# A change to a kernel

A Trainium2 kernel in raw Bass. Each change is traced through the code before it is run; then its result is given, and at the end why.

## The inputs

From the reference program:

~~~python
kernel_name = 'mk_conv_seq_d2_conv_nhwc256_r4_bc0e19'
~~~

The reference program's inputs, by name, type and shape:

~~~text
x: float32 [16, 56, 56, 64]
L0_conv_gamma: float32 [64]
L0_conv_beta: float32 [64]
L1_conv_n1_g: float32 [64]
L1_conv_n1_b: float32 [64]
L1_conv_n2_g: float32 [64]
L1_conv_n2_b: float32 [64]
L1_conv_w1: float32 [2, 8, 8, 8]
L1_conv_b1: float32 [2, 8, 8]
L1_conv_w2: float32 [2, 8, 8, 8]
L1_conv_b2: float32 [2, 8, 8]
L1_conv_mw1: float32 [64, 256]
L1_conv_mb1: float32 [256]
L1_conv_mw2: float32 [256, 64]
L1_conv_mb2: float32 [64]
~~~

## The kernel

This version passes the check below. Parts that the changes do not touch are left out, as marked.

~~~python
from contextlib import ExitStack
import numpy as np
import concourse.bass as bass
from concourse import mybir
F32 = mybir.dt.float32
F32R = mybir.dt.float32r
I32 = mybir.dt.int32
ALU = mybir.AluOpType
ACT = mybir.ActivationFunctionType
AX_X = mybir.AxisListType.X
B, H, W, C = 16, 56, 56, 64
N_TOK = B * H * W
NB = 8
BS = C // NB
HID = 4 * C
KF = H // 2 + 1
PAIRS = B // 2
ROWS = 2 * H
FREE = W * C
WP = W // 2
CH = C // 2
KR = 2 * KF
KHP = (KF + 1) // 2
SPEC = KF * KF
EPS_COV, EPS_LN, LAM = 1e-3, 1e-5, 0.01
HH = HID // 2
RSQRT_GUESS = 1597463007.0
SLICES = 7
SW = W // SLICES
S1, S2, L1, L2, INVW, TR, B_CHUNKS = 0, 8, 16, 24, 32, 40, 56
A_CHUNKS, C_CHUNKS = 14, 42
RING_A, RING_B, RING_C = 2, 4, 2
C_ACT, C_DVE = 28, 14
def first(i):
    return isinstance(i, int) and i == 0
def last_pair(i):
    return isinstance(i, int) and i == PAIRS - 1
def tr_at(k):
    return TR + k if k < 4 else TR + 4 + 2 * (k - 4)
def fin_at(k):
    return TR + 5 + 2 * k if k < 4 else TR + 8 + k
L1_DVE = (4, 6)
B_READERS = [("act",)] * B_CHUNKS
for _k in range(8):
    B_READERS[L2 + _k] = ("dve",)
    B_READERS[tr_at(_k)] = ("act", "dve")
    B_READERS[fin_at(_k)] = ("dve",)
for _k in L1_DVE:
    B_READERS[L1 + _k] = ("dve",)
def b_done(who, k):
    return sum(who in readers for readers in B_READERS[:k + 1])
B_ACT, B_DVE = (b_done(who, B_CHUNKS - 1) for who in ("act", "dve"))
X_BESIDE = {1: [[0], [], [1], []], 2: [[2], [], [3], []], 3: [[4], [5], [6], []]}
def lo_done(s):
    return 1 if s == 0 else 2 * s
def out_done(s):
    return C_DVE if s == SLICES - 1 else 2 * s + 3
def c_reader(k):
    if k == 0:
        return "dve", lo_done(0)
    s, j = (k - 1) // 6, (k - 1) % 6
    if j < 4:
        return "act", 4 * s + j + 1
    if j == 4 and s < SLICES - 1:
        return "dve", lo_done(s + 1)
    return "dve", out_done(s)
CONST_COLS = {"f1": 2 * KR, "f2": 4 * KF, "invw": 2 * 224, "invh": ROWS, "mask1": 128, "mask2": 128,
              "below": C, "minus": C, "ident": 128}
PARAM_COLS = {"w1": 256, "w2": 256, "mw1": HID, "mw2": 2 * 128, "beta": C, "g1": C, "b1": C, "mb2": C,
              "fb2": 256, "gamma": 1, "g2": 1, "b2": 1, "fb1": 2, "mb1": 2}
def offsets(cols):
    at, out = 0, {}
    for name, n in cols.items():
        out[name] = (at, at + n)
        at += n
    return out, at
def build(nc, x, consts, params, out):
    c_at, c_n = offsets(CONST_COLS)
    p_at, p_n = offsets(PARAM_COLS)
    x_v = x.rearrange("(t b) h w c -> t (b h) (w c)", b=2)
    out_v = out.rearrange("(t b) h w c -> t (b h) (w c)", b=2)
    with ExitStack() as ctx:
        def sb(name, shape, dtype=F32):
            return ctx.enter_context(nc.sbuf_tensor(name, shape, dtype))
        def sem(name):
            return ctx.enter_context(nc.semaphore(name))
        cst = sb("cst", [128, c_n])
        prm = sb("prm", [128, p_n])
        def cc(name, rows=128):
            return cst[0:rows, c_at[name][0]:c_at[name][1]]
        def pp(name, rows=128):
            return prm[0:rows, p_at[name][0]:p_at[name][1]]
        ident = cc("ident")
        wy = sb("wy", [128, 128])
        w1s = sb("w1s", [128, 256])
# ... lines 96 to 101 left out
        CW = 130
        xin = sb("xin", [ROWS, FREE])
        ybuf = sb("ybuf", [ROWS, FREE])
        hbuf = sb("hbuf", [ROWS, WP * CW])
        rbuf = sb("rbuf", [ROWS, WP * CW])
        fbuf = sb("fbuf", [ROWS, FREE])
        n2 = sb("n2", [ROWS, FREE])
        xT = sb("xT", [128, WP * ROWS])
        u_r = sb("u_r", [128, CH * 2 * KR])
        p_y = sb("p_y", [128, KHP * 256])
        o_g = sb("o_g", [128, FREE])
        n2T = sb("n2T", [128, 2, 4 * ROWS], F32R)
        hid = sb("hid", [HH, 2, 2, 4 * ROWS])
        oslice = sb("oslice", [ROWS, 2, SW * C])
        layer2 = sb("layer2", [2 * KR, L2_BUFS, 512])
        over = sb("over", [2 * KR, L2_BUFS, 512])
        under = sb("under", [2 * KR, L2_BUFS, 512])
        neg_lam = sb("neg_lam", [128, 1])
        stats = sb("stats", [ROWS, W, 6])
        small = sb("small", [ROWS, 10, W])
        psum = ctx.enter_context(nc.psum_tensor("psum", [128, 8, 512], F32))
        s_cst, s_prm, s_x = sem("s_cst"), sem("s_prm"), [sem(f"s_x{j}") for j in range(4)]
        s_ones, s_pilot, s_pilot_sb = sem("s_ones"), sem("s_pilot"), sem("s_pilot_sb")
        s_cent, s_gram = sem("s_cent"), sem("s_gram")
        s_first, s_cent_part = [sem(f"s_first{q}") for q in range(4)], sem("s_cent_part")
        s_dve, s_pe = sem("s_dve"), sem("s_pe")
# ... lines 128 to 145 left out
        DV_WEIGHTS = 7
        DV_MEAN = DV_WEIGHTS + 11
        DV_COV = DV_MEAN + 1
        DV_DIAG = DV_COV + 4 * (C - 1) - 1 + 3
        DV_W = DV_DIAG + 1 + 3 * 3 + 2
        DV_WY = DV_W + 2
        DV_ALL = DV_WY + 1
        PE_MEAN, PE_HB = 3, 4
# ... lines 154 to 161 left out
        h0_step, h0_half = sem("h0_step"), sem("h0_half")
        shrunk, y_ready = sem("shrunk"), sem("y_ready")
        n1_ready, h_ready, r_ready = sem("n1_ready"), sem("h_ready"), sem("r_ready")
        n2_ready, f_biased, hi_ready = sem("n2_ready"), sem("f_biased"), sem("hi_ready")
        stored = [sem("stored0"), sem("stored1")]
        ring_a = [psum[:, j, :] for j in range(RING_A)]
        ring_b = [psum[:, RING_A + j, :] for j in range(RING_B)]
        ring_c = [psum[:, RING_A + RING_B + j, :] for j in range(RING_C)]
        u_v = u_r[0:ROWS, :].rearrange("p (m j) -> p m j", j=CH)
        r_v = u_r[:, 0:W * 64].rearrange("p (w m) -> p w m", m=64)
        p_v = p_y[:, 0:2 * 2 * SPEC].rearrange("p (b h k w) -> p b h k w", b=2, h=2, k=KF)
        o_v = o_g[:, 0:2 * 2 * SPEC].rearrange("p (h k s w) -> p h s k w", h=2, s=2, k=KF)
        y_v = p_y[:].rearrange("p (k m) -> p k m", m=256)
        h_nat = hbuf[:, 0:FREE]
        r_nat = rbuf[:, 0:FREE]
        h_w = h_nat.rearrange("p (m j) -> p m j", j=CH)
        def quarter(q, cols):
            return slice(q * WP // 4 * cols, (q + 1) * WP // 4 * cols)
        def bc(ap2, n):
            return ap2.unsqueeze(2).broadcast_to((ROWS, n, C))
        def row(name, n):
            return pp(name, ROWS).unsqueeze(1).broadcast_to((ROWS, n, C))
        def layer_1_parts(k):
            part, half, b = k // 4, k // 2 % 2, k % 2
            a, z = L1_PARTS[part]
            t = ring_b[k % RING_B][:, 0:(z - a) * KF]
            return [(o_v[C * b:C * b + C, half, s, a:z, :], t[C * s:C * s + C, :].rearrange("p (k w) -> p k w", w=KF),
                     pp("fb1")[C * s:C * s + C, half:half + 1]) for s in range(2)]
        def turn_copy(copy, v, k):
            w0, n = TURN_WP[k]
            t = ring_b[tr_at(k) % RING_B][64 * v:64 * v + KR, 0:n * 128].rearrange("p (w b c) -> p b w c", b=2, c=C)
            g = o_g[:].rearrange("p (w v c) -> p w v c", v=2, c=C)
            for b in range(2):
                last = copy(g[C * b:C * b + KR, w0:w0 + n, v, :], t[:, b])
            return last
        with nc.Block() as block:
            @block.sync
            def _(sp):
                def load_for_covariance():
                    for q in range(4):
                        sp.dma_start(xin[:, quarter(q, 2 * C)], x_v[0][:, quarter(q, 2 * C)]).then_inc(s_first[q], 16)
# ... lines 203 to 210 left out
                def load(p):
                    src = x_v[p] if isinstance(p, int) else x_v[bass.ds(p, 1)].rearrange("o p f -> (o p) f")
                    sp.dma_start(xin[:], src).then_inc(x_in, 16)
                def store(p, s):
                    sp.wait_ge(c_dve, p * C_DVE + out_done(s))
                    o = out_v[p] if isinstance(p, int) else out_v[bass.ds(p, 1)].rearrange("o p f -> (o p) f")
                    sp.dma_start(o[:, s * SW * C:(s + 1) * SW * C], oslice[:, s % 2, :]).then_inc(stored[s % 2], 16)
# ... lines 218 to 233 left out
                sp.wait_ge(stored[1], 16 * 3 * PAIRS)
            @block.gpsimd
            def _(pool):
                nc.gpsimd.memset(pilot_w[:], 1.0 / ROWS).then_inc(s_ones, 1)
                for t in cent:
                    nc.gpsimd.memset(t[:].rearrange("p (w k) -> p w k", k=CW)[:, :, 2 * C:CW], 1.0).then_inc(s_ones, 1)
                nc.gpsimd.memset(neg_lam[:], -LAM).then_inc(s_ones, 1)
                nc.gpsimd.memset(wy[:], 0.0).then_inc(s_ones, 1)
                nc.gpsimd.memset(o_g[:], 0.0).then_inc(s_ones, 1)
                nc.gpsimd.memset(u_r[:], 0.0).then_inc(s_ones, 1)
                h3, y3, r3, f3 = (t.rearrange("p (w c) -> p w c", c=C) for t in (h_nat, ybuf[:], r_nat, fbuf[:]))
                def bias_h(i):
                    for k in range(1 if first(i) else 2):
                        h = h3[:, k * WP:(k + 1) * WP]
                        pool.wait_ge(n1_ready, i * 2 + k + (1 if first(i) else 0))
                        nc.gpsimd.tensor_tensor(h, h, row("b1", WP), ALU.add).then_inc(h_ready, 1)
                def residual(i):
                    if not isinstance(i, int) or i > 0:
                        pool.wait_ge(b_dve, i * B_DVE)
                    pool.wait_ge(h_ready, i * 2 + 1)
                    nc.gpsimd.tensor_tensor(r3, h3, y3, ALU.add).then_inc(r_ready, 1)
                def bias_f(i):
                    if last_pair(i):
                        for k in range(2):
                            pool.wait_ge(n2_ready, 2 * i + k + 1)
                            f = f3[:, k * WP:(k + 1) * WP]
                            nc.gpsimd.tensor_tensor(f, f, row("mb2", WP), ALU.add).then_inc(f_biased, 1)
                    else:
                        pool.wait_ge(n2_ready, 2 * i + 2)
                        nc.gpsimd.tensor_tensor(f3, f3, row("mb2", W), ALU.add).then_inc(f_biased, 1)
                def shrunk_sum(i):
                    for c in range(8):
                        half, k = c // 4, c % 4
                        n = L2_KP[k] * 128
                        pool.wait_ge(shrunk, i * 8 + c + 1)
                        yk = y_v[0:2 * KR, 4 * k:4 * k + L2_KP[k], :].rearrange("p k (m h j) -> p h k m j", h=2, j=CH)[:, half]
                        a, b = (m[:, c % L2_BUFS, 0:n].rearrange("p (k m j) -> p k m j", m=4, j=CH) for m in (over, under))
                        nc.gpsimd.tensor_tensor(yk, a, b, ALU.subtract).then_inc(y_ready, 1)
                pool.wait_ge(s_prm, 16)
                bias_h(0)
                pool.wait_ge(h0_half, 1)
                residual(0)
                shrunk_sum(0)
                bias_h(1)
                with pool.Fori(1, PAIRS - 1) as i:
                    residual(i)
                    bias_f(i - 1)
# ... lines 281 to 287 left out
            def _(dve):
                def rsqrt_newton(r, v, t, link):
                    link(nc.vector.tensor_scalar(r.bitcast(I32), v.bitcast(I32), -0.5, RSQRT_GUESS, ALU.mult, ALU.add))
                    for _ in range(3):
                        link(nc.vector.tensor_tensor(t, r, r, ALU.mult))
                        link(nc.vector.scalar_tensor_tensor(t, v, -0.5, t, ALU.mult, ALU.mult))
                        link(nc.vector.scalar_tensor_tensor(r, t, 1.5, r, ALU.add, ALU.mult))
                def covariance_and_factor():
                    count = [0]
                    def link(ins, wait=True):
                        ins.then_inc(s_dve, 1)
                        count[0] += 1
                        if wait:
                            dve.wait_ge(s_dve, count[0])
                    dve.wait_ge(s_pilot, 1)
                    nc.vector.tensor_copy(pilot[:], pil).then_inc(s_pilot_sb, 1)
                    dve.wait_ge(s_pilot_sb, 1)
                    dve.wait_ge(s_ones, 3)
                    def centred(t, cols_out, cols_in):
                        n = (cols_in.stop - cols_in.start) // (2 * C)
                        return nc.vector.tensor_tensor(
                            cent[t % 2][:, cols_out].rearrange("p (w k) -> p w k", k=CW)[:, :, 0:2 * C].rearrange("p w (t c) -> p w t c", t=2),
                            xbuf[t % 4][:, cols_in].rearrange("p (w t c) -> p w t c", t=2, c=C),
                            pilot[0:ROWS, :].unsqueeze(1).unsqueeze(1).broadcast_to((ROWS, n, 2, C)),
                            ALU.subtract)
                    def centre(t):
                        dve.wait_ge(s_x[t % 4], 16 * (t // 4) + (0 if t % 4 == 0 else 16))
                        if t >= 2:
                            dve.wait_ge(s_gram, t - 1)
                        centred(t, slice(0, WP * CW), slice(0, FREE)).then_inc(s_cent, 1)
                    for q in range(4):
                        if q > 0:
# ... lines 320 to 379 left out
                    dve.wait_ge(s_pe, PE_HB + C - 1 + 1)
                    dve.wait_ge(s_ones, MEMSETS)
                    link(nc.vector.tensor_copy(wy[0:C, 0:C], wt_ps))
                    link(nc.vector.tensor_copy(wy[C:2 * C, C:2 * C], wt_ps))
# ... lines 384 to 387 left out
                LN_LINKS = 17
                def stat_w(src, ws):
                    for w in ws:
                        last = nc.vector.bn_stats(stats[:, w, :], src[:, w * C:(w + 1) * C])
                    return last
                def mean_rstd(i, ln, half=None):
                    count = [1]
                    ws = slice(0, W) if half is None else slice(WP * half, WP * half + WP)
                    def link(ins):
                        ins.then_inc(ln_step[ln], 1)
                        count[0] += 1
                        return count[0]
                    def need(n):
                        dve.wait_ge(ln_step[ln], i * LN_LINKS + n + (LN_LINKS if half == 1 else 0))
                    need(1)
                    me, ve, mo, vo = (stats[:, ws, j] for j in (1, 2, 4, 5))
# ... lines 404 to 415 left out
                def norm_count(i, ln, n):
                    return i * (4 if ln == 0 else 2) + n
                def half_w(t, k):
                    return t[:, k * WP * C:(k + 1) * WP * C].rearrange("p (w c) -> p w c", c=C)
                def subtract_mean(src, dst, ln, k):
                    nc.vector.tensor_tensor(half_w(dst, k), half_w(src, k), bc(small[:, 5 * ln, k * WP:(k + 1) * WP], WP),
                                            ALU.subtract).then_inc(norm_step[ln], 1)
                def multiply_rstd(dst, i, ln, k):
                    dve.wait_ge(norm_step[ln], norm_count(i, ln, 2 * k + 1 if ln == 0 else k + 1))
                    return nc.vector.tensor_tensor(half_w(dst, k), half_w(dst, k),
                                                   bc(small[:, 5 * ln + 3, k * WP:(k + 1) * WP], WP), ALU.mult)
                def ln1_stats(i, parts):
                    dve.wait_ge(a_dve, (i + 1) * 7)
                    for q in parts:
                        last = stat_w(ybuf, range(7 * q, 7 * q + 7))
                        if q == 7:
                            last.then_inc(ln_step[0], 1)
                def ln1_subtract(i, k):
                    subtract_mean(ybuf, h_nat, 0, k)
                def ln1_rstd(i, k):
                    multiply_rstd(h_nat, i, 0, k).then_inc(norm_step[0], 1)
                def ln1_gain(i, k):
                    dve.wait_ge(norm_step[0], norm_count(i, 0, 2 * k + 2))
                    return nc.vector.tensor_tensor(half_w(h_nat, k), half_w(h_nat, k), row("g1", WP), ALU.mult)
                def ln1_last(i, k):
                    ln1_gain(i, k).then_inc(n1_ready, 1)
                def ln2(i):
                    mean_rstd(i, 1)
                    for k in range(2):
                        subtract_mean(fbuf, n2, 1, k)
                        multiply_rstd(n2, i, 1, k).then_inc(n2_ready, 1)
                def ev_whiten(i, ks):
                    if not isinstance(i, int) or i > 0:
                        dve.wait_ge(r_ready, i)
                    for k in ks:
                        dve.wait_ge(pe_a, i * A_CHUNKS + 7 + k + 1)
                        nc.vector.tensor_tensor(
                            ybuf[:, k * 512:(k + 1) * 512].rearrange("p (w c) -> p w c", c=C),
                            ring_a[(k + 7) % RING_A][0:ROWS, :].rearrange("p (w c) -> p w c", c=C),
                            row("beta", 8), ALU.add).then_inc(a_dve, 1)
                def ev_layer_1(i):
                    for k in L1_DVE:
                        dve.wait_ge(pe_b, i * B_CHUNKS + L1 + k + 1)
                        for dst, src, bias in layer_1_parts(k):
                            last = nc.vector.tensor_scalar(dst, src, bias, 0.0, ALU.add, ALU.max)
                        last.then_inc(b_dve, 1)
                def ev_layer_2(i, half, ks):
                    for k in ks:
                        c = 4 * half + k
                        dve.wait_ge(pe_b, i * B_CHUNKS + L2 + c + 1)
                        if c >= L2_BUFS or not isinstance(i, int) or i > 0:
                            dve.wait_ge(shrunk, i * 8 + c - L2_BUFS + 1)
                        n = L2_KP[k] * 128
                        nc.vector.tensor_tensor(
                            layer2[:, c % L2_BUFS, 0:n].rearrange("p (k m) -> p k m", m=128),
                            ring_b[c % RING_B][0:2 * KR, 0:n].rearrange("p (k m) -> p k m", m=128),
                            pp("fb2", 2 * KR)[:, 128 * half:128 * half + 128].unsqueeze(1).broadcast_to((2 * KR, n // 128, 128)),
                            ALU.add).then_inc(b_dve, 1)
                def ev_rest(i, s):
                    k = 0 if s == 0 else 5 + 6 * (s - 1)
                    dve.wait_ge(pe_c, i * C_CHUNKS + k + 1)
                    for v in range(2):
                        dve.wait_ge(hi_ready, i * 2 * SLICES + 2 * s + v + 1)
                        last = nc.vector.tensor_tensor(n2T[C * (1 - v):C * (1 - v) + C, v, :],
                                                       ring_c[k % RING_C][C * v:C * v + C, 0:4 * ROWS],
                                                       n2T[C * v:C * v + C, v, :].bitcast(F32), ALU.subtract)
                    last.then_inc(c_dve, 1)
                def ev_mlp(i, s):
# ... lines 484 to 494 left out
                def ev_turn(i, ks):
                    for k in ks:
                        dve.wait_ge(pe_b, i * B_CHUNKS + tr_at(k) + 1)
                        turn_copy(nc.vector.tensor_copy, 1, k).then_inc(b_dve, 1)
                def ev_inv_h(i, k):
                    if k == 0:
                        dve.wait_ge(r_ready, i + 1)
                    if k % 4 == 0 and not first(i):
                        dve.wait_ge(c_dve, (i - 1) * C_DVE + (out_done(3) if k == 0 else C_DVE))
                    at = fin_at(k)
                    dve.wait_ge(pe_b, i * B_CHUNKS + at + 1)
                    nc.vector.tensor_tensor(fbuf[:, k * 7 * C:(k + 1) * 7 * C], ring_b[at % RING_B][0:ROWS, 0:7 * C],
                                            r_nat[:, k * 7 * C:(k + 1) * 7 * C], ALU.add).then_inc(b_dve, 1)
                def ln2_stats(i, k):
                    dve.wait_ge(b_dve, i * B_DVE + b_done("dve", fin_at(k)))
                    last = stat_w(fbuf, range(7 * k, 7 * k + 7))
                    if k == 7 or k == 3 and last_pair(i):
                        last.then_inc(ln_step[1], 1)
                def step(i, ahead, behind):
                    def slice_(s, before, after):
                        before()
                        if behind and s < SLICES - 1:
                            ev_rest(i - 1, s + 1)
                        after()
                        if behind:
                            ev_mlp(i - 1, s)
                    def next_(what, *args):
                        if ahead:
                            what(i + 1, *args)
                    if behind:
                        for k in range(1, 8):
                            ln2_stats(i - 1, k)
                        ln2(i - 1)
                    next_(ev_whiten, [0, 1])
                    ev_layer_1(i)
                    if behind:
                        ev_rest(i - 1, 0)
                    slice_(0, lambda: next_(ev_whiten, [2, 3, 4, 5]), lambda: next_(ev_whiten, [6]))
                    slice_(1, lambda: (ev_layer_2(i, 0, [0, 1]), next_(ln1_stats, [0]), ev_layer_2(i, 0, [2])),
                           lambda: (ev_layer_2(i, 0, [3]), next_(ln1_stats, [1])))
                    slice_(2, lambda: (next_(ln1_stats, [2]), ev_layer_2(i, 1, [0]), next_(ln1_stats, [3]),
                                       ev_layer_2(i, 1, [1, 2])),
                           lambda: (ev_layer_2(i, 1, [3]), next_(ln1_stats, [4])))
                    slice_(3, lambda: (next_(ln1_stats, [5, 6, 7]), next_(mean_rstd, 0)), lambda: next_(ln1_subtract, 0))
                    slice_(4, lambda: (next_(ln1_rstd, 0), next_(ln1_last, 0)), lambda: next_(ln1_subtract, 1))
                    slice_(5, lambda: (next_(ln1_rstd, 1), ev_turn(i, [0, 1, 2])),
                           lambda: (ev_turn(i, [3]), next_(ln1_last, 1)))
                    def end_of_filter(ks):
                        for k in ks:
                            ev_turn(i, [4 + k])
                            ev_inv_h(i, k)
                            if not ahead and k > 0:
                                ln2_stats(i, k - 1)
                                if k == 3:
                                    ln2_stats(i, 3)
                    slice_(6, lambda: end_of_filter([0, 1, 2]), lambda: end_of_filter([3]))
                    if ahead:
                        ev_inv_h(i, 4)
                        ln2_stats(i, 0)
                        for k in range(5, 8):
                            ev_inv_h(i, k)
# ... lines 556 to 602 left out
            def _(pe):
                def covariance():
                    pe.wait_ge(s_ones, 1)
                    pe.wait_ge(s_first[0], 16)
                    nc.tensor.matmul(pil, pilot_w[:], xin[:, 0:C], start=True, stop=True).then_inc(s_pilot, 1)
                    def gram_tile(j, count, first_tile):
                        for w in range(WP):
# ... lines 610 to 622 left out
                    pe.wait_ge(s_dve, DV_WEIGHTS + 3)
                    nc.tensor.matmul(row_ps, gtmp[:, C:C + 1], ident[0:C, 0:C], start=True, stop=True).then_inc(s_pe, 1)
                    pe.wait_ge(s_dve, DV_WEIGHTS + 4)
                    nc.tensor.matmul(outer_ps, rowd[:, 0:C], rowd[:, 0:C], start=True, stop=True).then_inc(s_pe, 1)
                    pe.wait_ge(s_dve, DV_WEIGHTS + 6)
                    nc.tensor.matmul(mcol_ps, rowd[:, 2 * C:4 * C], ident[0:1, 0:1], start=True, stop=True).then_inc(s_pe, 1)
                    pe.wait_ge(s_prm, 16)
                    pe.wait_ge(s_dve, DV_MEAN)
# ... lines 631 to 634 left out
                def factor():
# ... lines 636 to 648 left out
                    pe.wait_ge(s_dve, DV_W)
                    nc.tensor.transpose(wt_ps, ediag[:], ident[0:C, 0:C]).then_inc(s_pe, 1)
                def free_b(i, k):
                    j = k - RING_B
                    if j < 0:
                        if isinstance(i, int) and i == 0:
                            return ring_b[k % RING_B]
                        i, j = i - 1, j + B_CHUNKS
                    if "act" in B_READERS[j]:
                        pe.wait_ge(b_act, i * B_ACT + b_done("act", j))
                    if "dve" in B_READERS[j]:
                        pe.wait_ge(b_dve, i * B_DVE + b_done("dve", j))
                    return ring_b[k % RING_B]
# ... lines 662 to 689 left out
                def whiten(i, ks):
                    pe.wait_ge(a_act, i * 7 + 7)
                    for k in ks:
# ... lines 693 to 695 left out
                        for j in range(4):
                            w = 4 * k + j
                            last = nc.tensor.matmul(t[0:ROWS, j * 128:(j + 1) * 128], xT[:, w * ROWS:(w + 1) * ROWS],
                                                    wy[:], start=True, stop=True)
                        last.then_inc(pe_a, 1)
                def dft_h(i):
                    pe.wait_ge(h_ready, i * 2 + 1)
                    if isinstance(i, int) and i == 0:
                        pe.wait_ge(h0_half, 1)
                    for k in range(8):
                        t = free_b(i, S1 + k)
                        for j in range(4):
                            last = nc.tensor.matmul(t[0:ROWS, j * 2 * KR:(j + 1) * 2 * KR], h_w[:, :, 4 * k + j],
                                                    cc("f1", ROWS), start=True, stop=True)
                        last.then_inc(pe_b, 1)
                def dft_w(i):
                    pe.wait_ge(b_act, i * B_ACT + b_done("act", S2 - 1))
                    for k in range(8):
                        t = free_b(i, S2 + k)
                        for j in range(min(4, KF - 4 * k)):
                            last = nc.tensor.matmul(t[:, j * 4 * KF:(j + 1) * 4 * KF], u_r[0:ROWS, (4 * k + j) * 128:(4 * k + j + 1) * 128],
                                                    cc("f2", ROWS), start=True, stop=True)
                        last.then_inc(pe_b, 1)
                def layer_1(i):
                    for k in range(8):
                        part, half, b = k // 4, k // 2 % 2, k % 2
                        pe.wait_ge(b_act, i * B_ACT + b_done("act", S2 + 3 if part == 0 else L1 - 1))
                        t = free_b(i, L1 + k)
                        a, z = L1_PARTS[part]
                        nc.tensor.matmul(t[:, 0:(z - a) * KF], w1s[:, 128 * half:128 * half + 128],
                                         p_v[:, b, half, a:z, :].rearrange("p k w -> p (k w)"),
                                         start=True, stop=True).then_inc(pe_b, 1)
                def layer_2(i, half, k):
                    if half == 0 and k == 0:
                        pe.wait_ge(b_act, i * B_ACT + b_done("act", L2 - 1))
                        pe.wait_ge(b_dve, i * B_DVE + b_done("dve", L2 - 1))
                    t = free_b(i, L2 + 4 * half + k)
                    for j in range(L2_KP[k]):
                        kh = 2 * (4 * k + j)
                        last = nc.tensor.matmul(t[0:2 * KR, j * 128:j * 128 + 128],
                                                o_g[:, (half * KF + kh) * KR:(half * KF + kh + 2) * KR],
                                                w2s[:, 128 * half:128 * half + 128], start=True, stop=True)
                    last.then_inc(pe_b, 1)
                def inverse(r, n):
                    table = cc("invw", n * KR)[:, 224 * r:224 * r + 224]
                    return table if n == 2 else table.rearrange("p (w m) -> p w m", m=4)[:, :, 0:2]
                def inv_w(i, ks):
                    for k in ks:
                        pe.wait_ge(y_ready, i * 8 + 4 + k // 2 + 1)
                        t = free_b(i, INVW + k)
                        for j in range(min(2, KHP - 2 * k)):
                            kp = 2 * k + j
                            n = min(2, KF - 2 * kp)
                            for r in range(2):
                                last = nc.tensor.matmul(t[:, j * 224:j * 224 + n * 112],
                                                        y_v[0:n * KR, kp, 128 * r:128 * r + 128],
                                                        inverse(r, n), start=(r == 0), stop=(r == 1))
                        last.then_inc(pe_b, 1)
                def turn(i, ks):
                    pe.wait_ge(b_act, i * B_ACT + b_done("act", TR - 1))
                    for k in ks:
                        t = free_b(i, tr_at(k))
                        w0, n = TURN_WP[k]
                        for j in range(n):
                            last = nc.tensor.transpose(t[:, j * 128:j * 128 + 128],
                                                       u_r[:, (w0 + j) * 128:(w0 + j + 1) * 128], ident)
                        last.then_inc(pe_b, 1)
                def inv_h(i, k):
                    pe.wait_ge(b_act, i * B_ACT + b_done("act", tr_at(k)))
                    pe.wait_ge(b_dve, i * B_DVE + b_done("dve", tr_at(k)))
                    t = free_b(i, fin_at(k))
                    nc.tensor.matmul(t[0:ROWS, 0:7 * C], cc("invh", GR), o_g[0:GR, k * 7 * C:(k + 1) * 7 * C],
                                     start=True, stop=True).then_inc(pe_b, 1)
                def transpose_n(i, s):
                    k = 0 if s == 0 else 5 + 6 * (s - 1)
# ... lines 771 to 775 left out
                    for j in range(4):
                        w = 4 * s + j
                        last = nc.tensor.transpose(t[:, j * ROWS:(j + 1) * ROWS], n2[:, w * 128:w * 128 + 128],
                                                   ident[0:ROWS, 0:ROWS])
                    last.then_inc(pe_c, 1)
                def mlp(i, s, fill):
                    pe.wait_ge(c_dve, i * C_DVE + lo_done(s))
                    for v in range(2):
                        for m in range(2):
# ... lines 785 to 787 left out
                            for wt, p in ((mw1h, 0), (mw1l, 1)):
                                last = nc.tensor.matmul(t[:, 0:4 * ROWS], wt[:, HH * m:HH * m + HH], n2T[:, v, :],
                                                        start=(p == 0), stop=(p == 1))
                            last.then_inc(pe_c, 1)
# ... lines 792 to 807 left out
                def step(i, ahead, ahead2, behind):
                    def slice_(s, fill):
                        if behind:
                            mlp(i - 1, s, fill)
                        else:
                            for j in range(4):
                                fill(j)
                    def whiten_next(j):
                        if ahead and j < 3:
                            whiten(i + 1, [4 + j])
                    def and_x(s, what):
                        def both(j):
                            what(j)
                            if ahead2:
                                transpose_x(i + 2, X_BESIDE[s][j])
                        return both
                    dft_h(i)
                    if ahead:
                        whiten(i + 1, [0])
                    dft_w(i)
                    if ahead:
                        whiten(i + 1, [1])
                    layer_1(i)
                    if behind:
                        transpose_n(i - 1, 0)
                    if ahead:
                        whiten(i + 1, [2, 3])
                    slice_(0, whiten_next)
                    slice_(1, and_x(1, lambda j: layer_2(i, 0, j)))
                    slice_(2, and_x(2, lambda j: layer_2(i, 1, j)))
                    slice_(3, and_x(3, lambda j: inv_w(i, [j])))
                    slice_(4, lambda j: inv_w(i, [4 + j]))
                    slice_(5, lambda j: turn(i, [j]))
                    slice_(6, lambda j: (turn(i, [4 + j]), inv_h(i, j)))
                    for k in range(4, 8):
                        inv_h(i, k)
                covariance()
                factor()
                pe.wait_ge(s_dve, DV_WY)
                pe.wait_ge(s_ones, MEMSETS)
                whiten(0, range(7))
                transpose_x(1, range(7))
                step(0, True, True, False)
                with pe.Fori(1, PAIRS - 2) as i:
                    step(i, True, True, True)
                step(PAIRS - 2, True, False, True)
                step(PAIRS - 1, False, False, True)
                transpose_n(PAIRS - 1, 0)
                for s in range(SLICES):
                    mlp(PAIRS - 1, s, lambda j: None)
            @block.scalar
            def _(act):
                def ev_x(i, ks):
                    for k in ks:
                        act.wait_ge(pe_a, i * A_CHUNKS + k + 1)
                        nc.scalar.activation(xT[:, k * 4 * ROWS:(k + 1) * 4 * ROWS], ring_a[k % RING_A][:, 0:4 * ROWS],
                                             ACT.Identity, bias=negm[:]).then_inc(a_act, 1)
                def ev_dft_h(i):
                    for k in range(8):
                        act.wait_ge(pe_b, i * B_CHUNKS + S1 + k + 1)
                        nc.scalar.copy(u_v[:, :, 4 * k:4 * k + 4],
                                       ring_b[k % RING_B][0:ROWS, 0:8 * KR].rearrange("p (j m) -> p m j", j=4)
                                       ).then_inc(b_act, 1)
                def ev_dft_w(i):
                    for k in range(8):
                        act.wait_ge(pe_b, i * B_CHUNKS + S2 + k + 1)
                        n = min(4, KF - 4 * k)
                        t = ring_b[k % RING_B][:, 0:n * 4 * KF].rearrange("p (k s h w) -> p s h k w", s=2, h=2, w=KF)
                        for b in range(2):
                            for s in range(2):
                                last = nc.scalar.copy(p_v[C * s:C * s + C, b, :, 4 * k:4 * k + n, :],
                                                      t[C * b:C * b + C, s])
                        last.then_inc(b_act, 1)
                def ev_layer_1(i):
                    for k in range(8):
                        if k not in L1_DVE:
                            act.wait_ge(pe_b, i * B_CHUNKS + L1 + k + 1)
                            for dst, src, bias in layer_1_parts(k):
                                last = nc.scalar.activation(dst, src, ACT.Relu, bias=bias)
                            last.then_inc(b_act, 1)
                def ev_inv_w(i, ks):
                    for k in ks:
                        act.wait_ge(pe_b, i * B_CHUNKS + INVW + k + 1)
                        if k < 7:
                            src = ring_b[k % RING_B][:, 0:448].rearrange("p (j w m) -> p w j m", j=2, m=4)
                            dst = r_v[:, :, 8 * k:8 * k + 8].rearrange("p w (j m) -> p w j m", m=4)
                        else:
                            src = ring_b[k % RING_B][:, 0:112].rearrange("p (w m) -> p w m", m=2)
                            dst = r_v[:, :, 8 * k:8 * k + 2]
                        nc.scalar.copy(dst, src).then_inc(b_act, 1)
                def ev_turn(i, ks):
                    for k in ks:
                        act.wait_ge(pe_b, i * B_CHUNKS + tr_at(k) + 1)
                        turn_copy(nc.scalar.copy, 0, k).then_inc(b_act, 1)
                def ev_n2(i, s):
                    k = 0 if s == 0 else 5 + 6 * (s - 1)
                    act.wait_ge(pe_c, i * C_CHUNKS + k + 1)
                    for v in range(2):
                        nc.scalar.copy(n2T[C * v:C * v + C, v, :],
                                       ring_c[k % RING_C][C * v:C * v + C, 0:4 * ROWS]).then_inc(hi_ready, 1)
                def gelu(i, s, fill):
                    for q in range(4):
                        k = 1 + 6 * s + q
                        act.wait_ge(pe_c, i * C_CHUNKS + k + 1)
                        nc.scalar.activation(hid[:, q % 2, q // 2, :], ring_c[k % RING_C][:, 0:4 * ROWS], ACT.Gelu,
                                             bias=hbias[:, q % 2:q % 2 + 1]).then_inc(c_act, 1)
                        if q % 2 == 0:
                            fill(q // 2)
                    fill(2)
                    if s < SLICES - 1:
                        ev_n2(i, s + 1)
                    fill(3)
                def shrink(i, c):
                    n = L2_KP[c % 4] * 128
                    v = layer2[:, c % L2_BUFS, 0:n]
                    act.wait_ge(b_dve, i * B_DVE + b_done("dve", L2 + c))
                    if c >= L2_BUFS or not isinstance(i, int) or i > 0:
                        act.wait_ge(y_ready, i * 8 + c - L2_BUFS + 1)
                    nc.scalar.activation(over[:, c % L2_BUFS, 0:n], v, ACT.Relu, bias=neg_lam[0:2 * KR, :])
                    nc.scalar.activation(under[:, c % L2_BUFS, 0:n], v, ACT.Relu, bias=neg_lam[0:2 * KR, :],
                                         scale=-1.0).then_inc(shrunk, 1)
                def step(i, ahead2, behind):
                    def slice_(s, fill):
                        if behind:
                            gelu(i - 1, s, fill)
                        else:
                            for j in range(4):
                                fill(j)
                    def x_next(s, j):
                        if ahead2:
                            ev_x(i + 2, X_BESIDE[s][j])
                    def shrink_late(s, j):
                        x_next(s, j)
                        c = 4 * (s - 1) + j - 1
                        if c >= 0:
                            shrink(i, c)
                    def first_inv_w(j):
                        if j == 0:
                            shrink(i, 7)
                        ev_inv_w(i, [j])
                        x_next(3, j)
                    ev_dft_h(i)
                    ev_dft_w(i)
                    ev_layer_1(i)
                    if behind:
                        ev_n2(i - 1, 0)
                    slice_(0, lambda j: None)
                    slice_(1, lambda j: shrink_late(1, j))
                    slice_(2, lambda j: shrink_late(2, j))
                    slice_(3, first_inv_w)
                    slice_(4, lambda j: ev_inv_w(i, [4 + j]))
                    slice_(5, lambda j: ev_turn(i, [j]))
                    slice_(6, lambda j: ev_turn(i, [4 + j]))
                act.wait_ge(s_dve, DV_MEAN)
                act.wait_ge(s_ones, MEMSETS)
                act.wait_ge(s_prm, 16)
                ev_x(0, range(7))
                ev_x(1, range(7))
                step(0, True, False)
                act.wait_ge(s_dve, DV_ALL)
                with act.Fori(1, PAIRS - 2) as i:
                    step(i, True, True)
                step(PAIRS - 2, False, True)
                step(PAIRS - 1, False, True)
                ev_n2(PAIRS - 1, 0)
                for s in range(SLICES):
                    gelu(PAIRS - 1, s, lambda j: None)
GR = C + KR
L2_KP = [4, 4, 4, KHP - 12]
L2_BUFS = 2
MEMSETS = 7
L1_PARTS = [(0, 15), (15, KF)]
TURN_WP = [(7 * (k // 2) + (0 if k % 2 == 0 else 4), 4 if k % 2 == 0 else 3) for k in range(8)]
def constants():
    at, n = offsets(CONST_COLS)
    c = np.zeros((128, n), np.float32)
    def put(name, m):
        c[:m.shape[0], at[name][0]:at[name][1]] = m.reshape(m.shape[0], -1)
    pos, k = np.arange(H), np.arange(KF)
    cos = np.cos(2 * np.pi * (np.outer(pos, k) % H) / H)
    sin = np.sin(2 * np.pi * (np.outer(pos, k) % H) / H)
    f1 = np.zeros((2, H, KF, 2, 2))
    for b in range(2):
        f1[b, :, :, b, 0] = cos / H
        f1[b, :, :, b, 1] = -sin / H
    put("f1", f1.reshape(ROWS, -1))
    f2 = np.zeros((W, 2, 2, 2, KF))
    for h in range(2):
        f2[:, h, 0, h, :] = cos
        f2[:, h, 1, h, :] = sin
    put("f2", f2.reshape(ROWS, -1))
    wk = np.where((k == 0) | (k == KF - 1), 0.5, 1.0)
    inv = np.zeros((2, 2, KF, 2, W, 2, 2))
    for q in range(2):
        for s, sign in enumerate((1.0, -1.0)):
            inv[q, s, :, 0, :, q, 0] = (wk * cos).T
            inv[q, s, :, 0, :, q, 1] = sign * (wk * sin).T
            inv[q, s, :, 1, :, q, 0] = -(wk * sin).T
            inv[q, s, :, 1, :, q, 1] = sign * (wk * cos).T
    put("invw", inv.reshape(2 * KR, -1))
    ih = np.zeros((2, 64, 2, H))
    for b in range(2):
        ih[b, 0:KR:2, b] = (2 * wk * cos).T / H
        ih[b, 1:KR:2, b] = -(2 * wk * sin).T / H
    put("invh", ih.reshape(128, -1))
    same = np.kron(np.eye(CH // BS), np.ones((BS, BS)))
    m1 = np.zeros((2, 2, CH, 2, 2, CH))
    for cs, r in ((0, 0), (0, 1), (1, 0), (1, 1)):
        for s, sign in enumerate((1.0, -1.0)):
            to_re = (cs == r)
            coef = {(0, 0): 1.0, (1, 1): sign, (0, 1): sign, (1, 0): -1.0}[cs, r]
            m1[cs, r, :, s, 0] = same * coef * (1.0 if to_re else -1.0)
            m1[cs, r, :, s, 1] = same * coef
    put("mask1", m1.reshape(128, -1))
    m2 = np.zeros((2, 2, CH, 2, 2, CH))
    for b in range(2):
        for r in range(2):
            m2[b, r, :, 0, b] = same * (1.0 if r == 0 else -1.0)
            m2[b, r, :, 1, b] = same
    put("mask2", m2.reshape(128, -1))
    put("below", -np.tril(np.ones((C, C)), -1))
    put("minus", -np.eye(C))
    put("ident", np.eye(128))
    return c
def layout(i):
    at, n = offsets(PARAM_COLS)
    p = np.zeros((128, n), np.float32)
    def put(name, m):
        p[:m.shape[0], at[name][0]:at[name][1]] = m.reshape(m.shape[0], -1)
    def rows(v):
        return np.broadcast_to(v.reshape(1, -1), (128, v.size))
    G = CH // BS
    w1 = i["L1_conv_w1"].reshape(2, 2, G, BS, BS)
    w2 = i["L1_conv_w2"].reshape(2, 2, G, BS, BS)
    a = np.zeros((2, 2, G, BS, 2, 2, 2, G, BS), np.float32)
    for cs in range(2):
        for r in range(2):
# ... lines 1045 to 1054 left out
    put("mw1", np.tile(i["L1_conv_mw1"], (2, 1)))
# ... lines 1056 to 1062 left out
    fb2 = i["L1_conv_b2"].reshape(2, 2, CH).transpose(1, 0, 2)
    put("fb2", rows(np.broadcast_to(fb2[:, :, None, :], (2, 2, 2, CH))))
    put("gamma", i["L0_conv_gamma"].reshape(C, 1))
    put("g2", np.tile(i["L1_conv_n2_g"], 2).reshape(128, 1))
    put("b2", np.tile(i["L1_conv_n2_b"], 2).reshape(128, 1))
# ... lines 1068 to 1071 left out
def kernel(**inputs):
# ... lines 1073 to 1078 left out
    aps = {k: nc.dram_tensor(k, v.shape, F32, kind="ExternalInput").ap() for k, v in arrays.items()}
    out = nc.dram_tensor("out_dram", (B, H, W, C), F32, kind="ExternalOutput").ap()
# ... lines 1081 to 1084 left out
~~~

## The check

Each version is built for the chip and then run in the instruction-level simulator with its race detector on. The run must end, and the outputs must be finite and agree with the reference within bounds. A version can fail by a data race, a semaphore race, a deadlock, NaN or inf, wrong values, a read of memory that it has not written, or a refusal by the build. The simulator fills memory that was never written with NaN and refuses most reads of bytes that still belong to an earlier tile.

## Change 1, to the kernel above

~~~diff
--- before.py
+++ after.py
@@ -64,7 +64,7 @@
     if j == 4 and s < SLICES - 1:
         return "dve", lo_done(s + 1)
     return "dve", out_done(s)
-CONST_COLS = {"f1": 2 * KR, "f2": 4 * KF, "invw": 2 * 224, "invh": ROWS, "mask1": 128, "mask2": 128,
+CONST_COLS = {"f1": 2 * KR, "f2": 4 * KF, "invw": 112, "invh": ROWS, "mask1": 128, "mask2": 128,
               "below": C, "minus": C, "ident": 128}
 PARAM_COLS = {"w1": 256, "w2": 256, "mw1": HID, "mw2": 2 * 128, "beta": C, "g1": C, "b1": C, "mb2": C,
               "fb2": 256, "gamma": 1, "g2": 1, "b2": 1, "fb1": 2, "mb1": 2}
@@ -109,13 +109,13 @@
         xT = sb("xT", [128, WP * ROWS])
         u_r = sb("u_r", [128, CH * 2 * KR])
         p_y = sb("p_y", [128, KHP * 256])
-        o_g = sb("o_g", [128, FREE])
+        o_g = sb("o_g", [128, (2 * KF + 1) * 64])
         n2T = sb("n2T", [128, 2, 4 * ROWS], F32R)
         hid = sb("hid", [HH, 2, 2, 4 * ROWS])
         oslice = sb("oslice", [ROWS, 2, SW * C])
-        layer2 = sb("layer2", [2 * KR, L2_BUFS, 512])
-        over = sb("over", [2 * KR, L2_BUFS, 512])
-        under = sb("under", [2 * KR, L2_BUFS, 512])
+        layer2 = sb("layer2", [GR, L2_BUFS, 512])
+        over = sb("over", [GR, L2_BUFS, 512])
+        under = sb("under", [GR, L2_BUFS, 512])
         neg_lam = sb("neg_lam", [128, 1])
         stats = sb("stats", [ROWS, W, 6])
         small = sb("small", [ROWS, 10, W])
@@ -170,8 +170,9 @@
         u_v = u_r[0:ROWS, :].rearrange("p (m j) -> p m j", j=CH)
         r_v = u_r[:, 0:W * 64].rearrange("p (w m) -> p w m", m=64)
         p_v = p_y[:, 0:2 * 2 * SPEC].rearrange("p (b h k w) -> p b h k w", b=2, h=2, k=KF)
-        o_v = o_g[:, 0:2 * 2 * SPEC].rearrange("p (h k s w) -> p h s k w", h=2, s=2, k=KF)
-        y_v = p_y[:].rearrange("p (k m) -> p k m", m=256)
+        o_k = o_g[:, 0:2 * KF * 64].rearrange("p (h k n) -> p h k n", h=2, k=KF)
+        o_v = o_k[:, :, :, 0:KR].rearrange("p h k (s w) -> p h s k w", s=2)
+        y_v = p_y[:, 0:KF * 128].rearrange("p (k m) -> p k m", m=128)
         h_nat = hbuf[:, 0:FREE]
         r_nat = rbuf[:, 0:FREE]
         h_w = h_nat.rearrange("p (m j) -> p m j", j=CH)
@@ -190,7 +191,7 @@
         def turn_copy(copy, v, k):
             w0, n = TURN_WP[k]
             t = ring_b[tr_at(k) % RING_B][64 * v:64 * v + KR, 0:n * 128].rearrange("p (w b c) -> p b w c", b=2, c=C)
-            g = o_g[:].rearrange("p (w v c) -> p w v c", v=2, c=C)
+            g = o_g[:, 0:FREE].rearrange("p (w v c) -> p w v c", v=2, c=C)
             for b in range(2):
                 last = copy(g[C * b:C * b + KR, w0:w0 + n, v, :], t[:, b])
             return last
@@ -241,6 +242,7 @@
                 nc.gpsimd.memset(wy[:], 0.0).then_inc(s_ones, 1)
                 nc.gpsimd.memset(o_g[:], 0.0).then_inc(s_ones, 1)
                 nc.gpsimd.memset(u_r[:], 0.0).then_inc(s_ones, 1)
+                nc.gpsimd.memset(p_y[:], 0.0).then_inc(s_ones, 1)
                 h3, y3, r3, f3 = (t.rearrange("p (w c) -> p w c", c=C) for t in (h_nat, ybuf[:], r_nat, fbuf[:]))
                 def bias_h(i):
                     for k in range(1 if first(i) else 2):
@@ -266,9 +268,16 @@
                         half, k = c // 4, c % 4
                         n = L2_KP[k] * 128
                         pool.wait_ge(shrunk, i * 8 + c + 1)
-                        yk = y_v[0:2 * KR, 4 * k:4 * k + L2_KP[k], :].rearrange("p k (m h j) -> p h k m j", h=2, j=CH)[:, half]
-                        a, b = (m[:, c % L2_BUFS, 0:n].rearrange("p (k m j) -> p k m j", m=4, j=CH) for m in (over, under))
-                        nc.gpsimd.tensor_tensor(yk, a, b, ALU.subtract).then_inc(y_ready, 1)
+                        a, b = (m[:, c % L2_BUFS, 0:n].rearrange("p (k r b j) -> p r k b j", r=2, b=2, j=CH) for m in (over, under))
+                        for n, (q, r) in enumerate(((0, 0), (1, 1), (0, 1), (1, 0))):
+                            if n == 2:
+                                pool.wait_ge(y_ready, i * 32 + 4 * c + 2)
+                            z = min(4 * k + L2_KP[k], (KF - q + 1) // 2)
+                            y = y_v[64 * r:64 * r + KR, 8 * k + q:2 * z - 1 + q:2, :].rearrange(
+                                "p k (b h j) -> p h k b j", b=2, h=2)[:, half]
+                            nc.gpsimd.tensor_tensor(y, a[64 * q:64 * q + KR, r, 0:z - 4 * k], b[64 * q:64 * q + KR, r, 0:z - 4 * k],
+                                                    ALU.subtract).then_inc(y_ready, 1)
+                        pool.wait_ge(y_ready, i * 32 + 4 * c + 4)
                 pool.wait_ge(s_prm, 16)
                 bias_h(0)
                 pool.wait_ge(h0_half, 1)
@@ -468,8 +477,8 @@
                         n = L2_KP[k] * 128
                         nc.vector.tensor_tensor(
                             layer2[:, c % L2_BUFS, 0:n].rearrange("p (k m) -> p k m", m=128),
-                            ring_b[c % RING_B][0:2 * KR, 0:n].rearrange("p (k m) -> p k m", m=128),
-                            pp("fb2", 2 * KR)[:, 128 * half:128 * half + 128].unsqueeze(1).broadcast_to((2 * KR, n // 128, 128)),
+                            ring_b[c % RING_B][0:GR, 0:n].rearrange("p (k m) -> p k m", m=128),
+                            pp("fb2", GR)[:, 128 * half:128 * half + 128].unsqueeze(1).broadcast_to((GR, n // 128, 128)),
                             ALU.add).then_inc(b_dve, 1)
                 def ev_rest(i, s):
                     k = 0 if s == 0 else 5 + 6 * (s - 1)
@@ -731,25 +740,17 @@
                         pe.wait_ge(b_dve, i * B_DVE + b_done("dve", L2 - 1))
                     t = free_b(i, L2 + 4 * half + k)
                     for j in range(L2_KP[k]):
-                        kh = 2 * (4 * k + j)
-                        last = nc.tensor.matmul(t[0:2 * KR, j * 128:j * 128 + 128],
-                                                o_g[:, (half * KF + kh) * KR:(half * KF + kh + 2) * KR],
+                        at = (half * KF + 2 * (4 * k + j)) * 64
+                        last = nc.tensor.matmul(t[0:GR, j * 128:j * 128 + 128], o_g[:, at:at + GR],
                                                 w2s[:, 128 * half:128 * half + 128], start=True, stop=True)
                     last.then_inc(pe_b, 1)
-                def inverse(r, n):
-                    table = cc("invw", n * KR)[:, 224 * r:224 * r + 224]
-                    return table if n == 2 else table.rearrange("p (w m) -> p w m", m=4)[:, :, 0:2]
                 def inv_w(i, ks):
                     for k in ks:
-                        pe.wait_ge(y_ready, i * 8 + 4 + k // 2 + 1)
+                        pe.wait_ge(y_ready, i * 32 + 4 * (4 + k // 2 + 1))
                         t = free_b(i, INVW + k)
-                        for j in range(min(2, KHP - 2 * k)):
-                            kp = 2 * k + j
-                            n = min(2, KF - 2 * kp)
-                            for r in range(2):
-                                last = nc.tensor.matmul(t[:, j * 224:j * 224 + n * 112],
-                                                        y_v[0:n * KR, kp, 128 * r:128 * r + 128],
-                                                        inverse(r, n), start=(r == 0), stop=(r == 1))
+                        for j in range(min(4, KF - 4 * k)):
+                            last = nc.tensor.matmul(t[:, j * 112:j * 112 + 112], y_v[0:GR, 4 * k + j, :], cc("invw", GR),
+                                                    start=True, stop=True)
                         last.then_inc(pe_b, 1)
                 def turn(i, ks):
                     pe.wait_ge(b_act, i * B_ACT + b_done("act", TR - 1))
@@ -889,8 +890,8 @@
                     for k in ks:
                         act.wait_ge(pe_b, i * B_CHUNKS + INVW + k + 1)
                         if k < 7:
-                            src = ring_b[k % RING_B][:, 0:448].rearrange("p (j w m) -> p w j m", j=2, m=4)
-                            dst = r_v[:, :, 8 * k:8 * k + 8].rearrange("p w (j m) -> p w j m", m=4)
+                            src = ring_b[k % RING_B][:, 0:448].rearrange("p (j w m) -> p w j m", j=4, m=2)
+                            dst = r_v[:, :, 8 * k:8 * k + 8].rearrange("p w (j m) -> p w j m", m=2)
                         else:
                             src = ring_b[k % RING_B][:, 0:112].rearrange("p (w m) -> p w m", m=2)
                             dst = r_v[:, :, 8 * k:8 * k + 2]
@@ -922,9 +923,9 @@
                     v = layer2[:, c % L2_BUFS, 0:n]
                     act.wait_ge(b_dve, i * B_DVE + b_done("dve", L2 + c))
                     if c >= L2_BUFS or not isinstance(i, int) or i > 0:
-                        act.wait_ge(y_ready, i * 8 + c - L2_BUFS + 1)
-                    nc.scalar.activation(over[:, c % L2_BUFS, 0:n], v, ACT.Relu, bias=neg_lam[0:2 * KR, :])
-                    nc.scalar.activation(under[:, c % L2_BUFS, 0:n], v, ACT.Relu, bias=neg_lam[0:2 * KR, :],
+                        act.wait_ge(y_ready, i * 32 + 4 * (c - L2_BUFS + 1))
+                    nc.scalar.activation(over[:, c % L2_BUFS, 0:n], v, ACT.Relu, bias=neg_lam[0:GR, :])
+                    nc.scalar.activation(under[:, c % L2_BUFS, 0:n], v, ACT.Relu, bias=neg_lam[0:GR, :],
                                          scale=-1.0).then_inc(shrunk, 1)
                 def step(i, ahead2, behind):
                     def slice_(s, fill):
@@ -975,7 +976,7 @@
 GR = C + KR
 L2_KP = [4, 4, 4, KHP - 12]
 L2_BUFS = 2
-MEMSETS = 7
+MEMSETS = 8
 L1_PARTS = [(0, 15), (15, KF)]
 TURN_WP = [(7 * (k // 2) + (0 if k % 2 == 0 else 4), 4 if k % 2 == 0 else 3) for k in range(8)]
 def constants():
@@ -997,14 +998,14 @@
         f2[:, h, 1, h, :] = sin
     put("f2", f2.reshape(ROWS, -1))
     wk = np.where((k == 0) | (k == KF - 1), 0.5, 1.0)
-    inv = np.zeros((2, 2, KF, 2, W, 2, 2))
-    for q in range(2):
-        for s, sign in enumerate((1.0, -1.0)):
-            inv[q, s, :, 0, :, q, 0] = (wk * cos).T
-            inv[q, s, :, 0, :, q, 1] = sign * (wk * sin).T
-            inv[q, s, :, 1, :, q, 0] = -(wk * sin).T
-            inv[q, s, :, 1, :, q, 1] = sign * (wk * cos).T
-    put("invw", inv.reshape(2 * KR, -1))
+    inv = np.zeros((GR, W, 2))
+    for s, sign in enumerate((1.0, -1.0)):
+        a, b = KF * s, KF * s + KF
+        inv[a:b, :, 0] = (wk * cos).T
+        inv[a:b, :, 1] = sign * (wk * sin).T
+        inv[64 + a:64 + b, :, 0] = -(wk * sin).T
+        inv[64 + a:64 + b, :, 1] = sign * (wk * cos).T
+    put("invw", inv)
     ih = np.zeros((2, 64, 2, H))
     for b in range(2):
         ih[b, 0:KR:2, b] = (2 * wk * cos).T / H
~~~

### Trace

1. Hunks in order.
 - `invw` goes from 448 to 112 constant columns.
 - `o_g` becomes (2*29+1)*64 = 3776 columns. `layer2`, `over` and `under` get GR = 64+58 = 122 rows.
 - `o_v` is rebuilt over `o_k` with 64 columns per frequency. `y_v` becomes 29 groups of 128 columns. `turn_copy` slices `o_g[:, 0:FREE]`.
 - A Pool memset of `p_y` is added, and MEMSETS becomes 8.
 - `shrunk_sum` issues four subtracts per chunk, with two self-waits on `y_ready`.
 - `ev_layer_2` covers 122 rows, and PE `layer_2` uses 122-column weights.
 - `inv_w` issues one matmul per frequency and `inverse` is removed. `ev_inv_w` changes its view.
 - `shrink` rescales its `y_ready` wait and uses 122 rows. The inverse table is rebuilt.

2. Space. `o_g` grows by 192*4 = 768 B per partition and `cst` shrinks by 336*4 = 1344 B. Added rows cost nothing per partition, so the net is -576 B and no limit is approached.

3. Does the memset count agree? The printed increments are `pilot_w` 1, the `cent` loop (two buffers, by `cent[t % 2]`) 2, `neg_lam`, `wy`, `o_g`, `u_r` 4, and `p_y` 1. The sum is 8 = MEMSETS. A wait for 8 is therefore reachable and covers the last memset. The DVE wait for 3 keeps its meaning, as the new memset comes later.

4. Could the `p_y` memset hit live data? ACT writes `p_v` only in `ev_dft_w`, after `act.wait_ge(s_ones, MEMSETS)`. PE's first reads come after its own wait for MEMSETS. Pool's first y write waits for `shrunk`, which ACT raises after that same wait. The definition of `xbuf` and the scratch views (lines 128 to 145) are left out; whether any uses `p_y` cannot be read.

5. PE `layer_2` indices. `at = (half*29 + 2*(4k+j))*64`. First: 0, reading 0:122. Middle, half 0, k=3, j=2: 28*64 = 1792, reading 1792:1914, whose second part is half 1, kh 0, as valid data that is discarded. Last, half 1: 57*64 = 3648, reading up to 3770, within 3776. Columns 3712 onward were zeroed and are never written again.

6. What sits in pad columns 58..63 of each group? They hold memset zeros at pair 0. Later `turn_copy` leaves inverse-transform values below column 3584, which are finite. They become PSUM partitions 58..63, pass through `ev_layer_2` and `shrink`, and Pool reads only 64q to 64q+58. Order: pair i's `turn_copy` writes precede `inv_h`, which waits for `b_act` and `b_dve` at `tr_at(k)`, and PE reads the pads after that in its own stream. NaN does not enter.

7. `inv_h` reads `o_g[0:122]`. Rows 58..63 meet zero rows in `invh` (only 0..57 of each 64 are filled) and hold finite values. The products are zero.

8. `shrunk_sum` shapes. With k=0, q=0: z = min(4,15) = 4, slice 0:7:2 gives 4 entries; q=1: slice 1:8:2 gives 4. With k=3, q=0: z=15, slice 24:29:2 gives 3 = 15-12. With q=1: z = min(15,14) = 14, slice 25:28:2 gives 2 = 14-12. All 29 frequencies are written once per half. The inner shape is (k, b, j) on both sides, three free dims. The name `n` is reused, but `a, b` are unpacked before the loop and `n` is set again for each c.

9. Column meaning. The former 4-way `m` split by `128 * r` in the weights, so m = (r, b). `mask2` agrees, with columns ordered (r, b, j). The new `(k r b j)` preserves that, and the output group `(b h j)` matches the old 128-column half. For q=1 the source rows 64..121 are kh+1 by step 5, hence target 8k+1.

10. Pool operand rules. Both inputs start at partition 64q and the output at 64r, 58 rows each, all SBUF. The Trainium skill's GPSIMD reference says core k serves its own 16 partitions and names no ban on a shifted output start; nothing printed exercises this on Pool, so it stays a residual risk. Its warning about consecutive Pool instructions concerns reading what another core just wrote. These subtracts read `over` and `under`, written by ACT under the `shrunk` wait, so no such dependency arises. Pairs (0,0),(1,1) write different partitions, as do (0,1),(1,0), and odd and even frequencies never share columns.

11. Semaphore values of `y_ready`. Chunk c begins at 32i+4c because of the closing wait for 4c+4. Two subtracts raise it to 4c+2, the third issues after that wait, and four give 4c+4. No later increment can meet a wait for an earlier one. For i=7, c=7 the end is 256; `pe_b` already reaches 448.

12. `shrink` at c=2 waits for 32i+4: chunk 0 done, the buffer's last reader. At c=0, i=1 it waits for 28: chunk 6 of pair 0 done, which used buffer 0. At c=1 it waits for 32. The reuse of `over` and `under` is closed. `layer2` remains guarded by `shrunk`, one per chunk.

13. `inv_w` waits. k=0 waits for 32i+20, meaning chunks 0..4, and reads kh 0..3 of both halves; chunk 4 is half 1, kh 0..7. k=7 waits for 32i+32 and reads kh 28 alone. Each read is behind its writers.

14. Rows 58..63 of `y_v` hold `p_v` values below column 3364, which ACT wrote on all 128 partitions, and zeros up to 3712. The table is zero there, as `inv` fills 0..57 and 64..121. Before the new memset those columns past 3364 would be unwritten; the memset settles the question.

15. Overwriting `p_y`. Pool's first y write follows PE `layer_2`, issued after all `layer_1` matmuls whose evacuations were awaited. The next pair's `ev_dft_w` waits for `pe_b` values after `inv_w`, which awaited all 32 increments. Neither direction is open.

16. Inverse result. Four outputs at j*112 end at 448, inside the 512-column bank. Each is one `start=True, stop=True` matmul with K=122, so the PSUM page's rule about cleared bits harms nothing. The old r sum is now inside K, with the same coefficients: cos and sign*sin for r=0, -sin and sign*cos for r=1. The evacuation puts kh*2+m at 8k+2j+m, as before; k=7 uses columns 0:112.

17. `fb2` is broadcast to 128 rows, so 122 rows are filled. `neg_lam[0:122]` is inside its 128 rows. `layer_1_parts` gets [64, k, 29] views of unchanged shape.

18. Weighing. No fault was found. The riskiest new access is PE's read of `y_v[0:GR]` with rows 58..63, closed by `nc.gpsimd.memset(p_y[:], 0.0)` with MEMSETS = 8 and the zero table rows. What remains is the shifted Pool output and unseen scratch aliases. The forecast is a pass.

Verdict before the run: it passes the check (chance of passing: 88 in 100).

### Result

The version passed the check. It also gave the right result on a Trainium2 chip.

## Why change 1 passed

A near version failed with a data race:

~~~text
RaceCondition: Serialization hazard (Pool instruction with Q7 core 0 reading SBUF partitions 64-79 then Pool instruction with Q7 core 4 reading SBUF partitions 64-79): the earlier instruction is Pool instruction #47 and engine Pool is only synchronized with Pool instructions through #39 when the current instruction issues; two Q7 cores both reading, or both writing, the same 16 SBUF partitions at the same time can corrupt data and hang the Pool engine (seen on trn2 hardware). Make the Pool engine wait for the earlier instruction's completion before it issues the current one.
Earlier instruction:
[cut]
~~~

From that version to this one (the hunks that bear on the fault; 2 others are left out):

~~~diff
--- before.py
+++ after.py
@@ -270,12 +270,13 @@
                         pool.wait_ge(shrunk, i * 8 + c + 1)
                         a, b = (m[:, c % L2_BUFS, 0:n].rearrange("p (k r b j) -> p r k b j", r=2, b=2, j=CH) for m in (over, under))
-                        for q in range(2):
-                            for r in range(2):
-                                z = min(4 * k + L2_KP[k], (KF - q + 1) // 2)
-                                y = y_v[64 * r:64 * r + KR, 8 * k + q:2 * z - 1 + q:2, :].rearrange(
-                                    "p k (b h j) -> p h k b j", b=2, h=2)[:, half]
-                                last = nc.gpsimd.tensor_tensor(y, a[64 * q:64 * q + KR, r, 0:z - 4 * k], b[64 * q:64 * q + KR, r, 0:z - 4 * k],
-                                                               ALU.subtract)
-                        last.then_inc(y_ready, 1)
+                        for n, (q, r) in enumerate(((0, 0), (1, 1), (0, 1), (1, 0))):
+                            if n == 2:
+                                pool.wait_ge(y_ready, i * 32 + 4 * c + 2)
+                            z = min(4 * k + L2_KP[k], (KF - q + 1) // 2)
+                            y = y_v[64 * r:64 * r + KR, 8 * k + q:2 * z - 1 + q:2, :].rearrange(
+                                "p k (b h j) -> p h k b j", b=2, h=2)[:, half]
+                            nc.gpsimd.tensor_tensor(y, a[64 * q:64 * q + KR, r, 0:z - 4 * k], b[64 * q:64 * q + KR, r, 0:z - 4 * k],
+                                                    ALU.subtract).then_inc(y_ready, 1)
+                        pool.wait_ge(y_ready, i * 32 + 4 * c + 4)
                 pool.wait_ge(s_prm, 16)
                 bias_h(0)
~~~

The easiest place to break was the handover from the last subtract to the next full-height Pool instruction. By the settled rule, a Pool instruction's Q7 cores are counted from the operand's start partition. A subtract with q = 1 reads `a[64 * q:64 * q + KR, ...]`, so core 0 reads partitions 64-79. `bias_h` and `residual` start at partition 0 over 112 rows, so their core 4 reads the same 64-79. The message forbids that overlap in time.

In the near version only `last.then_inc(y_ready, 1)` marked a chunk, and Pool never waited on it. `shrink` for chunk 7 waits only for chunk 5, so the last two chunks, eight subtracts, were unsynchronized. That fits the message: earlier #47, synchronized through #39. The pair is likely chunk 7's last subtract (q = 1, r = 1) and `bias_h(1)`. A 58-row subtract uses only four cores, so the core 4 reader cannot be a subtract.

Here `pool.wait_ge(y_ready, i * 32 + 4 * c + 4)` makes Pool await all four subtracts. On entry in pair 0, `residual(0)` is finished because `ev_whiten` waits `dve.wait_ge(r_ready, i)` before `ev_layer_2` feeds `shrink`. The middle wait is not needed by this rule: every subtract gives a given 16-partition block to the same core.

The trace in hindsight. The forecast was right, but by reasons that miss the main risk. Step 11 recorded the closing wait only as semaphore counting, never as what holds off the next full-height Pool instruction.

Step 10 is false where it applies "core k serves its own 16 partitions" to these operands: with start 64, core 0 serves 64-79. It then closed the question on read-after-write and on writes that do not overlap, while the message names two cores both reading. Step 18 consequently named the `y_v[0:GR]` pad rows as the riskiest access.

The other recounted numbers hold: 8 memsets, 3770 within 3776, -576 B and 256 increments.

The pass settles the shifted Pool output start and the possible scratch aliases of step 4, which rested on left-out lines, for the checker. The chip run gave the right result too. Removing only the middle wait: not run.

To carry over. When a full-height Pool instruction is split into ones that start at partition 64, map each operand's Q7 cores from its start partition and check that a wait or an explicit drain makes Pool await the earlier instruction's completion before it issues one in which a different core also reads, or also writes, the same 16 partitions: two reads are enough.
